# A change to a kernel

A Trainium2 kernel in raw Bass. Each change is traced through the code before it is run; then its result is given, and at the end why.

## The inputs

From the reference program:

~~~python
kernel_name = 'mk_flamingo_gated_d2_seqx_r8_96cc16'
~~~

The reference program's inputs, by name, type and shape:

~~~text
x: float32 [32, 64, 128]
ctx_1024: float32 [32, 64, 128]
mask_BxS2_bk0: bool [32, 64]
g_xattn: float32 [2]
g_ffn: float32 [2]
L0_xattn_ln_x_w: float32 [128]
L0_xattn_ln_x_b: float32 [128]
L0_xattn_ln_l_w: float32 [128]
L0_xattn_ln_l_b: float32 [128]
L0_xattn_Wq: float32 [128, 512]
L0_xattn_Wkv: float32 [128, 1024]
L0_xattn_q_scale: float32 [64]
L0_xattn_k_scale: float32 [64]
L0_xattn_Wo: float32 [512, 128]
L0_xattn_ln_o_w: float32 [128]
L0_xattn_ln_o_b: float32 [128]
L0_ffn_gate_w: float32 [16, 128]
L0_ffn_Wg: float32 [16, 256, 128]
L0_ffn_Wu: float32 [16, 256, 128]
L0_ffn_Wd: float32 [16, 128, 256]
L0_ffn_Ws_g: float32 [256, 128]
L0_ffn_Ws_u: float32 [256, 128]
L0_ffn_Ws_d: float32 [128, 256]
L1_xattn_wq_w: float32 [128, 128]
L1_xattn_wq_b: float32 [128]
L1_xattn_wk_w: float32 [128, 128]
L1_xattn_wk_b: float32 [128]
L1_xattn_wv_w: float32 [128, 128]
L1_xattn_wv_b: float32 [128]
L1_xattn_wo_w: float32 [128, 128]
L1_xattn_wo_b: float32 [128]
L1_ffn_w1: float32 [512, 128]
L1_ffn_b1: float32 [512]
L1_ffn_w2: float32 [128, 512]
L1_ffn_b2: float32 [128]
L1_ffn_gamma: float32 [128]
L1_ffn_beta: float32 [128]
~~~

## The kernel

This version passes the check below. Parts that the changes do not touch are left out, as marked.

~~~python
from contextlib import ExitStack
import concourse.bass as bass
from concourse import mybir
ALU = mybir.AluOpType
ACT = mybir.ActivationFunctionType
AX = mybir.AxisListType
F32 = mybir.dt.float32
BF16 = mybir.dt.bfloat16
U8 = mybir.dt.uint8
U32 = mybir.dt.uint32
P = 128
STOP = "D"
def wait(eng, sem, count):
    if isinstance(count, int) and count <= 0:
        return
    eng.wait_ge(sem, count)
class Steps:
    def __init__(self, eng, sem, base=0):
        self.eng, self.sem, self.base, self.n = eng, sem, base, 0
    def __call__(self, ins):
        self.n += 1
        ins.then_inc(self.sem, 1)
        self.eng.wait_ge(self.sem, self.base + self.n)
def pipelined(eng, tiles, front, back, both=None):
    if both is None:
        def both(t, tp):
            front(t + 1, 1 - tp)
            back(t, tp)
    front(0, 0)
    both(0, 0)
    both(1, 1)
    with eng.Fori(1, (tiles - 2) // 2) as j:
        both(2 * j, 0)
        both(2 * j + 1, 1)
    both(tiles - 2, 0)
    back(tiles - 1, 1)
# ... lines 37 to 48 left out
def build(nc, x, ctx, mask, g_xattn, g_ffn, ln_x_w, ln_x_b, ln_l_w, ln_l_b, Wq, Wkv, q_scale, k_scale, Wo,
          ln_o_w, ln_o_b, gate_w, Wg, Wu, Wd, Ws_g, Ws_u, Ws_d, wq_w, wq_b, wk_w, wk_b, wv_w, wv_b,
          wo_w, wo_b, w1, b1, w2, b2, gamma, beta, out):
    B, S, D = x.shape
    NT = B * S // P
    E = Wg.shape[0]
    CAP = S * 2 // E
    FE = Wg.shape[1]
    INNER = Wq.shape[1]
    DH0 = q_scale.shape[0]
    H0 = INNER // DH0
    HP = H0 // 2
    FF = w1.shape[0]
    EPS = 1e-5
    MAGIC = 1.5 * 2.0 ** 23
# ... lines 64 to 67 left out
    with ExitStack() as whole:
        def sb(name, shape, dt=F32, at=whole):
            return at.enter_context(nc.sbuf_tensor(name, shape, dt))
        def sem(name, at=whole):
            return at.enter_context(nc.semaphore(name))
        xs = sb("xs", [P, NT, D])
        cs = sb("cs", [P, NT, D])
        mean = sb("mean", [P, 2, NT])
        rstd = sb("rstd", [P, 2, NT])
        stats = sb("stats", [P, 2, NT, 6])
        neghalf = sb("neghalf", [P, 2 * NT])
        ident = sb("ident", [P, P])
# ... lines 80 to 82 left out
        tokid = sb("tokid", [P, 1])
        quad = sb("quad", [P, 4])
        halves = sb("halves", [E, 2, P], BF16)
# ... lines 86 to 95 left out
        gw_t = sb("gw_t", [P, E])
# ... lines 97 to 102 left out
        with ExitStack() as ph, nc.Block() as block:
# ... lines 104 to 125 left out
            def _(sp):
                for c in range(4):
                    n = NT // 4
                    sp.dma_start(xs[:, c * n:(c + 1) * n, :], x_tiles[:, c * n:(c + 1) * n, :]).then_inc(x_in[c], 16)
# ... lines 130 to 145 left out
            def _(act):
# ... lines 147 to 158 left out
                for i, v in enumerate((ln_o_w, ln_o_b, wo_b, b2, gamma, beta)):
                    act.dma_start(rows[:, i, :], v.rearrange("(o d) -> o d", o=1).to_broadcast([P, D])).then_inc(small_in, 16)
                act.dma_start(b1row[:], b1.rearrange("(o d) -> o d", o=1).to_broadcast([P, FF])).then_inc(small_in, 16)
                for i, v in enumerate((g_xattn, g_ffn)):
                    act.dma_start(gin[:, 2 * i:2 * i + 2], v.rearrange("(o d) -> o d", o=1).to_broadcast([P, 2])).then_inc(small_in, 16)
# ... lines 164 to 267 left out
        with ExitStack() as moe:
            x_tok = sb("x_tok", [P, E, NT, 2, CAP], at=moe)
            eo_T = sb("eo_T", [P, B, E, CAP], at=moe)
            sel_w = sb("sel_w", [P, NT, E * CAP], at=moe)
            xnT_all = sb("xnT_all", [P, NT, P], at=moe)
# ... lines 273 to 281 left out
def store(nc, o_tiles, xs):
    with nc.semaphore("stored") as stored, nc.Block() as block:
        @block.sync
        def _(sp):
            sp.dma_start(o_tiles, xs[:]).then_inc(stored, 16)
            sp.wait_ge(stored, 16)
def attention_0(nc, v):
    xs, cs, mean, rstd, stats, neghalf, ident = (v[n] for n in "xs cs mean rstd stats neghalf ident".split())
    cols, rows, wq_a, wkv_a, wo_a, maskbias, ones = (
        v[n] for n in "cols rows wq_a wkv_a wo_a maskbias ones".split())
    NT, D, S, INNER, H0, HP, DH0, EPS = (v[n] for n in "NT D S INNER H0 HP DH0 EPS".split())
    with ExitStack() as ph, nc.Block() as block:
        def sb(name, shape, dt=F32):
            return ph.enter_context(nc.sbuf_tensor("a0_" + name, shape, dt))
        def pb(name):
            return ph.enter_context(nc.psum_tensor("a0_" + name, [P, 512], F32))
        def sem(name):
            return ph.enter_context(nc.semaphore("a0_" + name))
        xn = sb("xn", [P, 2, 2, D])
# ... lines 301 to 309 left out
        mx = sb("mx", [P, 2, HP])
# ... lines 311 to 320 left out
        spare = sb("spare", [P, 1])
        p_q, p_k0, p_k1, p_v, p_tr, p_s, p_pT, p_o = (pb(n) for n in "q k0 k1 v tr s pT o".split())
        qk_bank = (p_q, p_k0, p_k1)
        vproj_done = sem("vproj_done")
        zeroed, xn_ready, xT_done, kvT_ready, proj_done, squared, reduced, normed, scaled, v_ready = (
            sem(n) for n in ("zeroed", "xn_ready", "xT_done", "kvT_ready", "proj_done", "squared", "reduced",
                             "normed", "scaled", "v_ready"))
        turned, turned_out, scored, shifted, exped, pT_done, prT_ready, mixed, att_ready, attT_done, attT_ready = (
            sem(n) for n in ("turned", "turned_out", "scored", "shifted", "exped", "pT_done", "prT_ready", "mixed",
                             "att_ready", "attT_done", "attT_ready"))
        y_done, y_stats, y_rstd, y_read, xb_ready, y_chain, x_new, maxed, inverted = (
            sem(n) for n in ("y_done", "y_stats", "y_rstd", "y_read", "xb_ready", "y_chain", "x_new",
# ... lines 333 to 335 left out
        def _(pool):
# ... lines 337 to 342 left out
            def out_norm(t, tp):
                nc.gpsimd.tensor_tensor(xb[:, tp, :], xs[:, t, :], rows[:, 1, :], ALU.add).then_inc(xb_ready, 1)
                pool.wait_ge(y_stats, t + 1)
                nc.gpsimd.tensor_tensor(yr[:, tp, :], ymv[:, tp, 1:2], neghalf[:, 0:1], ALU.pow).then_inc(y_rstd, 1)
            def turn(s, sp):
                if exists(s, NT):
                    inverse_norm(s, sp, 0)
                    inverse_norm(s, sp, 1)
                if exists(s - 2, NT):
                    out_norm(s - 2, sp)
                if exists(s, NT):
                    inverse_norm(s, sp, 2)
            turns(pool, NT, turn, FIRST, LAST)
        @block.tensor
        def _(pe):
            pe.wait_ge(v["wa_in"], 16 * 6)
            def xT(t, tp):
                pe.wait_ge(xn_ready, t + 1)
                wait(pe, turned_out, 4 * (t - 1))
                nc.tensor.transpose(p_tr[:, 0:P], xn[:, tp, 0, :], ident[:])
                nc.tensor.transpose(p_tr[:, P:2 * P], xn[:, tp, 1, :], ident[:]).then_inc(xT_done, 1)
# ... lines 364 to 384 left out
            def scores(t, tp, b):
                pe.wait_ge(turned_out, 4 * t + 3 + b)
                wait(pe, shifted, 2 * t + b)
# ... lines 388 to 426 left out
            def turn(s, sp):
# ... lines 428 to 464 left out
        def _(act):
            def affine(t, tp):
                act.wait_ge(xT_done, t + 1)
# ... lines 468 to 494 left out
            def exp(t, b):
                act.wait_ge(shifted, 2 * t + b + 1)
                nc.scalar.activation(pr[:, b], pr[:, b], ACT.Exp).then_inc(exped, 1)
            def probs_out(t, b):
                act.wait_ge(pT_done, 2 * t + b + 1)
                wait(act, mixed, 2 * (t - 1) + b + 1)
                nc.scalar.copy(prT[:, b].rearrange("p h k -> p (h k)"), p_pT[:]).then_inc(prT_ready, 1)
            def att_out(t, tp, b):
                act.wait_ge(attT_done, 2 * t + b + 1)
                wait(act, y_done, t)
                nc.scalar.copy(attT[:, tp, :, :, b, :],
                               p_o[:, 0:HP // 2 * P].rearrange("p (j a s) -> p j a s", j=HP // 2, a=2)).then_inc(attT_ready, 1)
            def turn(s, sp):
# ... lines 508 to 537 left out
            turns(act, NT, turn, FIRST, LAST)
        @block.vector
        def _(dve):
            def normalise(t, tp):
                wait(dve, xT_done, t - 1)
                nc.vector.tensor_scalar(xn[:, tp, 0, :], cs[:, t, :], mean[:, 0, bass.ds(t, 1)], rstd[:, 0, bass.ds(t, 1)],
                                        ALU.subtract, ALU.mult)
                nc.vector.tensor_scalar(xn[:, tp, 1, :], xs[:, t, :], mean[:, 1, bass.ds(t, 1)], rstd[:, 1, bass.ds(t, 1)],
                                        ALU.subtract, ALU.mult).then_inc(xn_ready, 1)
            def reduce(t, tp, i):
                dve.wait_ge(squared, 3 * t + i + 1)
                wait(dve, normed, 3 * (t - 2) + i + 1)
                nc.vector.tensor_reduce(ssq[:, tp, i, :], sq[:, (3 * tp + i) % 2, :].rearrange("p (h d) -> p h d", h=H0),
                                        AX.X, ALU.add).then_inc(reduced, 1)
            def scale(t, tp, i):
# ... lines 553 to 559 left out
                nc.vector.scalar_tensor_tensor(dst.rearrange("p (h d) -> p h d", h=H0),
                                               rn[:, tp, i, :].unsqueeze(2).to_broadcast([P, H0, DH0]), 1e12,
# ... lines 562 to 564 left out
            def shift(t, b):
                dve.wait_ge(scored, 2 * t + b + 1)
                nc.vector.tensor_reduce(mx[:, b, :], s3, AX.X, ALU.max).then_inc(maxed, 1)
                dve.wait_ge(maxed, 2 * t + b + 1)
                wait(dve, pT_done, 2 * (t - 1) + b + 1)
                nc.vector.tensor_tensor(pr[:, b], s3, mx[:, b, :].unsqueeze(2).to_broadcast([P, HP, P]),
                                        ALU.subtract).then_inc(shifted, 1)
            def attend(t, b):
                dve.wait_ge(mixed, 2 * t + b + 1)
                o3 = p_o[:, 0:HP * (DH0 + 1)].rearrange("p (h d) -> p h d", h=HP)
                nc.vector.reciprocal(rsum[:, b, :], o3[:, :, DH0]).then_inc(inverted, 1)
                dve.wait_ge(inverted, 2 * t + b + 1)
                wait(dve, attT_done, 2 * (t - 1) + b + 1)
                nc.vector.tensor_tensor(att[:, b], o3[:, :, 0:DH0],
                                        rsum[:, b, :].unsqueeze(2).to_broadcast([P, HP, DH0]),
                                        ALU.mult).then_inc(att_ready, 1)
            def read_output(t, tp):
                dve.wait_ge(y_done, t + 1)
                y = Steps(dve, y_chain, 2 * t)
                y(nc.vector.bn_stats(yst[:, tp, :], p_o[:, 0:D]))
                nc.vector.memset(spare[:], 0.0)
                y(nc.vector.bn_aggr(ymv[:, tp, :], yst[:, tp, :]))
                nc.vector.tensor_scalar(ymv[:, tp, 1:2], ymv[:, tp, 1:2], EPS, None, ALU.add).then_inc(y_stats, 1)
                nc.vector.scalar_tensor_tensor(yw[:, tp, :], p_o[:, 0:D], ymv[:, tp, 0:1], rows[:, 0, :],
                                               ALU.subtract, ALU.mult).then_inc(y_read, 1)
            def write_output(t, tp):
# ... lines 591 to 593 left out
                nc.vector.scalar_tensor_tensor(xs[:, t, :], yw[:, tp, :], yr[:, tp, :], xb[:, tp, :],
                                               ALU.mult, ALU.add).then_inc(x_new, 1)
            def next_stats(t):
                dve.wait_ge(x_new, t + 1)
                nc.vector.bn_stats(stats[:, 1, t, :], xs[:, t, :])
            def turn(s, sp):
                now, back, tail = exists(s, NT), exists(s - 1, NT), exists(s - 2, NT)
                if tail:
                    attend(s - 2, 1)
                if exists(s + 1, NT):
                    normalise(s + 1, 1 - sp)
                if now:
                    reduce(s, sp, 0)
                if back:
                    shift(s - 1, 0)
                if now:
                    reduce(s, sp, 1)
                    scale(s, sp, 0)
                if tail:
                    read_output(s - 2, sp)
                if back:
                    shift(s - 1, 1)
                if now:
                    scale(s, sp, 1)
                    reduce(s, sp, 2)
                if tail:
                    write_output(s - 2, sp)
                if back:
                    attend(s - 1, 0)
                if now:
                    scale(s, sp, 2)
                if tail:
                    next_stats(s - 2)
            turns(dve, NT, turn, FIRST, LAST)
def finish_stats(nc, dve, step, stats, mean, rstd, tmp, D, EPS):
    m_sum, m_dif, var = tmp[:, :, 0], tmp[:, :, 1], tmp[:, :, 2]
    step(nc.vector.tensor_tensor(m_sum, stats[:, 1, :, 1], stats[:, 1, :, 4], ALU.add))
    step(nc.vector.tensor_tensor(m_dif, stats[:, 1, :, 1], stats[:, 1, :, 4], ALU.subtract))
    step(nc.vector.tensor_scalar(mean[:, 1, :], m_sum, 0.5, None, ALU.mult))
    step(nc.vector.scalar_tensor_tensor(m_dif, m_dif, 0.25, m_dif, ALU.mult, ALU.mult))
    step(nc.vector.tensor_tensor(var, stats[:, 1, :, 2], stats[:, 1, :, 5], ALU.add))
    step(nc.vector.scalar_tensor_tensor(var, var, 1.0 / D, m_dif, ALU.mult, ALU.add))
    return nc.vector.tensor_scalar(rstd[:, 1, :], var, EPS, None, ALU.add)
# ... lines 637 to 644 stand in the diff
        def pb(name):
            return ph.enter_context(nc.psum_tensor("r_" + name, [P, 512], F32))
# ... lines 647 to 786 stand in the diff
    N = B * CAP
    with ExitStack() as ph, nc.Block() as block:
        def sb(name, shape, dt=F32):
            return ph.enter_context(nc.sbuf_tensor("e_" + name, shape, dt))
        def pb(name):
            return ph.enter_context(nc.psum_tensor("e_" + name, [P, 512], F32))
        def sem(name):
            return ph.enter_context(nc.semaphore("e_" + name))
        w_nat = sb("w_nat", [P, 2, 6, P])
        w_T = sb("w_T", [P, 2, 6, P])
        hg = sb("hg", [P, 2, 2 * N])
        h = sb("h", [P, 2, 2 * N])
        p_w0, p_w1, p_g0, p_g1, p_u0, p_u1, p_e0, p_e1 = (pb(n) for n in "w0 w1 g0 g1 u0 u1 e0 e1".split())
        p_g, p_u, p_e = (p_g0, p_g1), (p_u0, p_u1), (p_e0, p_e1)
        w_in = (sem("w_in0"), sem("w_in1"))
        turned, wT_gu, wT_d, gate_done, up_done, act_done, h_ready, down_done, out_ready = (
            sem(n) for n in ("turned", "wT_gu", "wT_d", "gate_done", "up_done", "act_done", "h_ready", "down_done",
                             "out_ready"))
        @block.sync
        def _(sp):
            def load(e, ep, n):
                wait(sp, turned, 2 * (e - 1))
                sp.dma_start(w_nat[:, ep, 0:2, :], Wg[e].rearrange("(c p) d -> p c d", p=P)).then_inc(w_in[ep], 16)
                sp.dma_start(w_nat[:, ep, 2:4, :], Wu[e].rearrange("(c p) d -> p c d", p=P)).then_inc(w_in[ep], 16)
                sp.dma_start(w_nat[:, ep, 4:6, :], Wd[e].rearrange("d (c f) -> d c f", f=P)).then_inc(w_in[ep], 16)
            load(0, 0, 0)
            load(1, 1, 0)
            with sp.Fori(1, E // 2) as j:
                load(2 * j, 0, j)
                load(2 * j + 1, 1, j)
        @block.tensor
        def _(pe):
            def turn(e, ep, turns):
                pe.wait_ge(w_in[ep], 48 * (turns + 1))
                wait(pe, wT_gu, e)
                for i in range(4):
                    last = nc.tensor.transpose(p_w0[:, i * P:(i + 1) * P], w_nat[:, ep, i, :], ident[:])
                last.then_inc(turned, 1)
                wait(pe, wT_d, e)
                for i in range(2):
                    last = nc.tensor.transpose(p_w1[:, i * P:(i + 1) * P], w_nat[:, ep, 4 + i, :], ident[:])
                last.then_inc(turned, 1)
            def up(e, ep):
                pe.wait_ge(wT_gu, e + 1)
                tokens = x_tok[:, e].rearrange("p t b c -> p (t b c)")
                wait(pe, act_done, e - 1)
                for i in range(2):
                    last = nc.tensor.matmul(p_g[ep][:, i * N:(i + 1) * N], w_T[:, ep, i, :], tokens,
# ... lines 835 to 849 left out
            def both(e, ep, turns):
                turn(e + 1, 1 - ep, turns)
                down(e, ep)
                up(e + 1, 1 - ep)
            turn(0, 0, 0)
            up(0, 0)
            both(0, 0, 0)
            both(1, 1, 1)
            with pe.Fori(1, E // 2 - 1) as j:
                both(2 * j, 0, j)
                both(2 * j + 1, 1, j + 1)
            both(E - 2, 0, E // 2 - 1)
            down(E - 1, 1)
        @block.scalar
        def _(act):
            def front(e, ep):
                act.wait_ge(turned, 2 * e + 1)
                wait(act, up_done, e - 1)
                nc.scalar.copy(w_T[:, ep, 0:4, :].rearrange("p i k -> p (i k)"), p_w0[:]).then_inc(wT_gu, 1)
            def gelu(e, ep):
                act.wait_ge(gate_done, e + 1)
                wait(act, h_ready, e - 1)
                nc.scalar.activation(hg[:, ep, :], p_g[ep][:], ACT.Gelu).then_inc(act_done, 1)
            pipelined(act, E, lambda e, ep: (front(e, ep), gelu(e, ep)), lambda e, ep: None)
        @block.vector
        def _(dve):
            def front(e, ep):
                dve.wait_ge(turned, 2 * e + 2)
                wait(dve, down_done, e - 1)
                nc.vector.tensor_copy(w_T[:, ep, 4:6, :].rearrange("p i k -> p (i k)"), p_w1[:, 0:2 * P]).then_inc(wT_d, 1)
# ... lines 880 to 884 left out
            def back(e, ep):
                dve.wait_ge(down_done, e + 1)
                nc.vector.tensor_copy(eo_T[:, :, e, :], p_e[ep][:, 0:N].rearrange("p (b c) -> p b c", c=CAP))\
                    .then_inc(out_ready, 1)
            def both(e, ep):
                front(e + 1, 1 - ep)
                back(e, ep)
                product(e + 1, 1 - ep)
            pipelined(dve, E, lambda e, ep: (front(e, ep), product(e, ep)), back, both)
def combine(nc, v):
    xs, stats, ident, gates, ws_t = (v[n] for n in "xs stats ident gates ws_t".split())
    eo_T, sel_w, xnT_all = (v[n] for n in "eo_T sel_w xnT_all".split())
    NT, D, S, E, CAP = (v[n] for n in "NT D S E CAP".split())
    with ExitStack() as ph, nc.Block() as block:
        def sb(name, shape, dt=F32):
            return ph.enter_context(nc.sbuf_tensor("c_" + name, shape, dt))
        def pb(name):
            return ph.enter_context(nc.psum_tensor("c_" + name, [P, 512], F32))
        def sem(name):
            return ph.enter_context(nc.semaphore("c_" + name))
# ... lines 905 to 908 left out
        p_t0, p_t1, p_h0, p_h1, p_y0, p_y1 = (pb(n) for n in "t0 t1 h0 h1 y0 y1".split())
        p_t, p_h, p_y = (p_t0, p_t1), (p_h0, p_h1), (p_y0, p_y1)
        stage_ready, turn_done, turn_ready, up_done, act_done, h_ready, y_done, x_new = (
            sem(n) for n in ("stage_ready", "turn_done", "turn_ready", "up_done", "act_done", "h_ready", "y_done", "x_new"))
        @block.gpsimd
        def _(pool):
            def stage(t, tp):
                wait(pool, turn_done, t - 1)
                nc.gpsimd.tensor_copy(staged[:, tp, 0:2, :],
                                      eo_T[:, bass.ds(2 * t, 2), :, :].rearrange("p b e c -> p b (e c)"))
                nc.gpsimd.tensor_copy(staged[:, tp, 2, :], sel_w[:, t, :]).then_inc(stage_ready, 1)
            pipelined(pool, NT, stage, lambda t, tp: None)
        @block.tensor
        def _(pe):
            def front(t, tp):
                pe.wait_ge(stage_ready, t + 1)
                wait(pe, turn_ready, t - 1)
                for i in range(3):
                    last = nc.tensor.transpose(p_t[tp][:, i * P:(i + 1) * P], staged[:, tp, i, :], ident[:])
                last.then_inc(turn_done, 1)
                wait(pe, h_ready, t - 1)
                for i in range(4):
                    last = nc.tensor.matmul(p_h[tp][:, i * P:(i + 1) * P], ws_t[:, i, :], xnT_all[:, t, :],
                                            start=True, stop=True)
                last.then_inc(up_done, 1)
            def back(t, tp):
                pe.wait_ge(h_ready, t + 1)
                pe.wait_ge(turn_ready, t + 1)
                wait(pe, x_new, t - 1)
                for i in range(2):
                    nc.tensor.matmul(p_y[tp][:, 0:D], h[:, tp, i, :], ws_t[:, 4 + i, :], start=(i == 0), stop=False,
                                     skip_group_check=True)
                for b in range(2):
                    last = nc.tensor.matmul(p_y[tp][b * S:(b + 1) * S, 0:D], turned[:, tp, 2, b * S:(b + 1) * S],
                                            turned[:, tp, b, :], start=False, stop=True, skip_group_check=True)
                last.then_inc(y_done, 1)
            pipelined(pe, NT, front, back)
        @block.scalar
        def _(act):
            def front(t, tp):
                act.wait_ge(turn_done, t + 1)
                wait(act, y_done, t - 1)
                nc.scalar.copy(turned[:, tp].rearrange("p i k -> p (i k)"), p_t[tp][:, 0:3 * P]).then_inc(turn_ready, 1)
                act.wait_ge(up_done, t + 1)
                wait(act, h_ready, t - 1)
                nc.scalar.activation(hg[:, tp, :], p_h[tp][:, 0:2 * P], ACT.Gelu).then_inc(act_done, 1)
            pipelined(act, NT, front, lambda t, tp: None)
        @block.vector
        def _(dve):
            def front(t, tp):
                dve.wait_ge(act_done, t + 1)
                wait(dve, y_done, t - 1)
                nc.vector.tensor_tensor(h[:, tp].rearrange("p i k -> p (i k)"), hg[:, tp, :], p_h[tp][:, 2 * P:4 * P],
                                        ALU.mult).then_inc(h_ready, 1)
            def back(t, tp):
                dve.wait_ge(y_done, t + 1)
                nc.vector.scalar_tensor_tensor(xs[:, t, :], p_y[tp][:, 0:D], gates[:, 2:3], xs[:, t, :],
                                               ALU.mult, ALU.add).then_inc(x_new, 1)
                dve.wait_ge(x_new, t + 1)
                nc.vector.bn_stats(stats[:, 1, t, :], xs[:, t, :])
            pipelined(dve, NT, front, back)
def attention_1(nc, v):
    xs, cs, mean, rstd, stats, neghalf, ident, quad = (
        v[n] for n in "xs cs mean rstd stats neghalf ident quad".split())
    cols, rows, w_c = (v[n] for n in "cols rows w_c".split())
    NT, D, S, EPS = (v[n] for n in "NT D S EPS".split())
    G, DH = 4, 8
    HP = 2 * G
    with ExitStack() as ph, nc.Block() as block:
        def sb(name, shape, dt=F32):
            return ph.enter_context(nc.sbuf_tensor("a1_" + name, shape, dt))
        def pb(name, shape=(P, 512)):
            return ph.enter_context(nc.psum_tensor("a1_" + name, list(shape), F32))
        def sem(name):
            return ph.enter_context(nc.semaphore("a1_" + name))
        tmp = sb("tmp", [P, NT, 4])
        xn = sb("xn", [P, 2, 2, D])
# ... lines 986 to 990 left out
        mx = sb("mx", [P, 2, G, 4])
# ... lines 992 to 998 left out
        p_T, p_qv, p_pT, p_o = (pb(n) for n in "T qv pT o".split())
        WIDE = 4 * (DH + 1)
        (var_ready, norm_ready, chain, zeroed, c_ready, xn_ready, turned, turned_out, qkv_done, q_ready,
         k4_ready, v_ready, scored, maxed, shifted, exped, pT_done, prT_ready, mixed, inverse, att_ready, aT_done,
         oT_ready, y_done, xb_ready, x_new) = (
            sem(n) for n in ("var_ready", "norm_ready", "chain", "zeroed", "c_ready", "xn_ready", "turned",
# ... lines 1005 to 1009 left out
        def _(pool):
            pool.wait_ge(var_ready, 1)
            nc.gpsimd.tensor_tensor(rstd[:, 1, :], rstd[:, 1, :], neghalf[:, 0:NT], ALU.pow).then_inc(norm_ready, 1)
            def stage(t, tp):
                wait(pool, turned, t - 1)
                nc.gpsimd.tensor_copy(xn[:, tp, 0, :], cs[:, t, :]).then_inc(c_ready, 1)
            def biased(t, tp):
                wait(pool, x_new, t - 1)
                nc.gpsimd.tensor_tensor(xb[:, tp, :], xs[:, t, :], rows[:, 2, :], ALU.add).then_inc(xb_ready, 1)
            def turn(s, sp):
                if exists(s + 2, NT):
                    stage(s + 2, sp)
                if exists(s - 1, NT):
                    biased(s - 1, 1 - sp)
            turns(pool, NT, turn, FIRST, LAST)
        @block.tensor
        def _(pe):
            def turn_over(t, tp):
                pe.wait_ge(c_ready, t + 1)
                pe.wait_ge(xn_ready, t + 1)
# ... lines 1030 to 1032 left out
                nc.tensor.transpose(p_T[:, P:2 * P], xn[:, tp, 1, :], ident[:]).then_inc(turned, 1)
# ... lines 1034 to 1043 left out
            def scores(t, tp, b):
                if b == 0:
                    pe.wait_ge(k4_ready, t + 1)
                    pe.wait_ge(q_ready, t + 1)
                    wait(pe, shifted, t)
# ... lines 1049 to 1071 left out
            def att_T(t, tp):
                pe.wait_ge(att_ready, t + 1)
                nc.tensor.transpose(p_o[:, 320:320 + P], att[:, tp, :], ident[:]).then_inc(aT_done, 1)
            def out_proj(t, tp):
                pe.wait_ge(oT_ready, t + 1)
                nc.tensor.matmul(p_o[:, 0:D], oT[:, tp, :], w_c[:, 3, :], start=True, stop=True).then_inc(y_done, 1)
            def turn(s, sp):
                now, back, tail, ahead = exists(s, NT), exists(s - 1, NT), exists(s - 2, NT), exists(s + 1, NT)
                if now:
                    scores(s, sp, 0)
                if tail:
                    att_T(s - 2, sp)
                if now:
                    scores(s, sp, 1)
                if back:
                    probs_T(s - 1, 1 - sp, 0)
                if tail:
                    out_proj(s - 2, sp)
                if ahead:
                    project(s + 1, 1 - sp)
                if back:
                    probs_T(s - 1, 1 - sp, 1)
                    mix(s - 1, 1 - sp, 0)
                if exists(s + 2, NT):
                    turn_over(s + 2, sp)
                if back:
                    mix(s - 1, 1 - sp, 1)
# ... lines 1099 to 1101 left out
        def _(act):
            def turn_out(t, tp):
                act.wait_ge(turned, t + 1)
                wait(act, qkv_done, t - 1)
                nc.scalar.copy(cT[:, tp], p_T[:, 0:P].rearrange("p (b s) -> p b s", b=2).unsqueeze(2)
                               .to_broadcast([P, 2, 2, S])).then_inc(turned_out, 1)
                nc.scalar.copy(xT[:, tp, :], p_T[:, P:2 * P]).then_inc(turned_out, 1)
            def queries_out(t, tp):
                act.wait_ge(qkv_done, t + 1)
                wait(act, scored, t - 1)
                nc.scalar.activation(q[:, tp].rearrange("p b s -> p (b s)"), p_qv[:, 0:P], ACT.Identity,
                                     bias=cols[:, 5:6]).then_inc(q_ready, 1)
            def values_out(t, tp):
                act.wait_ge(qkv_done, t + 1)
                wait(act, mixed, 2 * (t - 1))
                for b in range(2):
                    for a in range(2):
                        src = p_qv[a * S:(a + 1) * S, (1 + b) * P:(2 + b) * P].rearrange("p (n h e) -> p n h e", n=HP, h=2)
                        nc.scalar.copy(vals[a * S:(a + 1) * S, tp, :, b, a, 0:DH], src[:, :, a]).then_inc(v_ready, 1)
            def exp(t, tp):
                act.wait_ge(shifted, t + 1)
                flat = pr[:, tp].rearrange("p h s -> p (h s)")
                nc.scalar.activation(flat, flat, ACT.Exp).then_inc(exped, 1)
            def probs_out(t, b):
                act.wait_ge(pT_done, 2 * t + b + 1)
                wait(act, mixed, 2 * (t - 1) + b + 1)
                nc.scalar.copy(prT[:, b].rearrange("p i k -> p (i k)"), p_pT[:]).then_inc(prT_ready, 1)
            def att_out(t, tp):
                act.wait_ge(aT_done, t + 1)
                wait(act, y_done, t)
                nc.scalar.activation(oT[:, tp, :], p_o[:, 320:320 + P], ACT.Identity, bias=cols[:, 7:8]).then_inc(oT_ready, 1)
            def turn(s, sp):
                back, ahead = exists(s - 1, NT), exists(s + 1, NT)
                if exists(s - 2, NT):
                    att_out(s - 2, sp)
                if back:
                    probs_out(s - 1, 0)
                if ahead:
                    queries_out(s + 1, 1 - sp)
                if back:
                    probs_out(s - 1, 1)
                if ahead:
                    values_out(s + 1, 1 - sp)
                if exists(s + 2, NT):
                    turn_out(s + 2, sp)
                if exists(s, NT):
                    exp(s, sp)
# ... lines 1149 to 1151 left out
        def _(dve):
            finish_stats(nc, dve, Steps(dve, chain), stats, mean, rstd, tmp, D, EPS).then_inc(var_ready, 1)
# ... lines 1154 to 1158 left out
            dve.wait_ge(norm_ready, 1)
            s4 = p_s[:, :, 0:4 * S].rearrange("p g (i s) -> p g i s", s=S)
            def normalise(t, tp):
                wait(dve, turned, t - 1)
                nc.vector.tensor_scalar(xn[:, tp, 1, :], xs[:, t, :], mean[:, 1, bass.ds(t, 1)], rstd[:, 1, bass.ds(t, 1)],
                                        ALU.subtract, ALU.mult).then_inc(xn_ready, 1)
# ... lines 1165 to 1172 left out
            def row_max(t, tp):
                dve.wait_ge(scored, t + 1)
                nc.vector.tensor_reduce(mx[:, tp], s4, AX.X, ALU.max).then_inc(maxed, 1)
            def shift(t, tp):
                dve.wait_ge(maxed, t + 1)
                wait(dve, pT_done, 2 * (t - 1))
                nc.vector.tensor_tensor(pr[:, tp].rearrange("p (g h) s -> p g h s", g=G), s4,
                                        mx[:, tp].unsqueeze(3).to_broadcast([P, G, 4, S]),
                                        ALU.subtract).then_inc(shifted, 1)
# ... lines 1182 to 1195 left out
            def output(t, tp):
                dve.wait_ge(y_done, t + 1)
                dve.wait_ge(xb_ready, t + 1)
                nc.vector.tensor_tensor(xs[:, t, :], p_o[:, 0:D], xb[:, tp, :], ALU.add).then_inc(x_new, 1)
# ... lines 1200 to 1202 left out
            def turn(s, sp):
                now, tail = exists(s, NT), exists(s - 2, NT)
                if tail:
                    attend(s - 2, sp)
                if exists(s + 2, NT):
                    normalise(s + 2, sp)
                if now:
                    row_max(s, sp)
                if tail:
                    output(s - 2, sp)
                if exists(s + 1, NT):
                    keys(s + 1, 1 - sp)
                if now:
                    shift(s, sp)
                if tail:
                    next_stats(s - 2)
            turns(dve, NT, turn, FIRST, LAST)
def ffn_1(nc, v, o_tiles):
    xs, mean, rstd, stats, neghalf, identb = (v[n] for n in "xs mean rstd stats neghalf identb".split())
    gates, rows, b1row, w1_t, w2_t, wmean = (v[n] for n in "gates rows b1row w1_t w2_t wmean".split())
    NT, D, FF, EPS, MAGIC = (v[n] for n in "NT D FF EPS MAGIC".split())
    C = FF // P
    with ExitStack() as ph, nc.Block() as block:
        def sb(name, shape, dt=F32):
            return ph.enter_context(nc.sbuf_tensor("f_" + name, shape, dt))
        def pb(name, dt=F32, n=512):
            return ph.enter_context(nc.psum_tensor("f_" + name, [P, n], dt))
        def sem(name):
            return ph.enter_context(nc.semaphore("f_" + name))
# ... lines 1232 to 1246 left out
        (var_ready, norm_ready, chain, norm_chain, hq_ready, aT_done, aT_ready, up_done, hid_ready, gelu_done,
         quant_chain, gq_ready, bT_done, bT_ready, y_done, xb_ready, x_new, stored) = (
            sem(n) for n in ("var_ready", "norm_ready", "chain", "norm_chain", "hq_ready", "aT_done", "aT_ready",
# ... lines 1250 to 1252 left out
        def _(sp):
            with sp.Fori(0, NT) as t:
                sp.wait_ge(x_new, t + 1)
                sp.dma_start(o_tiles[:, t, :], xs[:, t, :]).then_inc(stored, 16)
            sp.wait_ge(stored, 16 * NT)
        @block.gpsimd
        def _(pool):
            pool.wait_ge(var_ready, 1)
            nc.gpsimd.tensor_tensor(rstd[:, 1, :], rstd[:, 1, :], neghalf[:, 0:NT], ALU.pow).then_inc(norm_ready, 1)
            def front(t, tp):
                wait(pool, x_new, t - 1)
                nc.gpsimd.tensor_tensor(xb[:, tp, :], xs[:, t, :], rows[:, 3, :], ALU.add).then_inc(xb_ready, 1)
            pipelined(pool, NT, front, lambda t, tp: None)
        @block.tensor
        def _(pe):
            def turn(t, tp):
                pe.wait_ge(hq_ready, t + 1)
                wait(pe, aT_ready, t - 1)
                nc.tensor.transpose(p_a[tp][:, 0:P], hq[:, tp, :], identb[:]).then_inc(aT_done, 1)
# ... lines 1272 to 1287 left out
            def both(t, tp):
                turn(t + 1, 1 - tp)
                turn_hidden(t, tp)
                up(t + 1, 1 - tp)
                down(t, tp)
# ... lines 1293 to 1295 left out
        def _(act):
            def front(t, tp):
                act.wait_ge(aT_done, t + 1)
                wait(act, up_done, t - 1)
                nc.scalar.copy(hT[:, tp, :], p_a[tp][:, 0:P]).then_inc(aT_ready, 1)
# ... lines 1301 to 1304 left out
            def back(t, tp):
                act.wait_ge(bT_done, t + 1)
                wait(act, y_done, t - 1)
                nc.scalar.copy(gT[:, tp].rearrange("p c k -> p (c k)"), p_b[tp][:, 0:FF]).then_inc(bT_ready, 1)
            def both(t, tp):
                front(t + 1, 1 - tp)
                back(t, tp)
                gelu(t + 1, 1 - tp)
            pipelined(act, NT, lambda t, tp: (front(t, tp), gelu(t, tp)), back, both)
        @block.vector
        def _(dve):
            step = Steps(dve, chain)
# ... lines 1317 to 1328 left out
            def norm(t, tp):
                step = Steps(dve, norm_chain, 8 * t)
# ... lines 1331 to 1351 left out
            def both(t, tp):
                norm(t + 1, 1 - tp)
                requantise(t, tp)
                hidden(t + 1, 1 - tp)
                output(t, tp)
# ... lines 1357 to 1384 left out
~~~

## The check

Each version is built for the chip and then run in the instruction-level simulator with its race detector on. The run must end, and the outputs must be finite and agree with the reference within bounds. A version can fail by a data race, a semaphore race, a deadlock, NaN or inf, wrong values, a read of memory that it has not written, or a refusal by the build. The simulator fills memory that was never written with NaN and refuses most reads of bytes that still belong to an earlier tile.

## Change 1, to the kernel above

~~~diff
--- before.py
+++ after.py
@@ -637,8 +637,10 @@
 def routing(nc, v):
     xs, mean, rstd, stats, neghalf, ident, tokid, gw_t = (
         v[n] for n in "xs mean rstd stats neghalf ident tokid gw_t".split())
-    x_tok, sel_w, xnT_all, halves = (v[n] for n in "x_tok sel_w xnT_all halves".split())
+    x_tok, sel_w, xnT_all = (v[n] for n in "x_tok sel_w xnT_all".split())
     NT, D, S, E, CAP, EPS = (v[n] for n in "NT D S E CAP EPS".split())
+    QT = 4
+    HT = P // E
     with ExitStack() as ph, nc.Block() as block:
         def sb(name, shape, dt=F32):
             return ph.enter_context(nc.sbuf_tensor("r_" + name, shape, dt))
@@ -647,140 +649,146 @@
         def sem(name):
             return ph.enter_context(nc.semaphore("r_" + name))
         tmp = sb("tmp", [P, NT, 4])
-        xn = sb("xn", [P, 2, D])
-        xnT = sb("xnT", [P, 2, P])
-        negmax = sb("negmax", [P, 2, 1])
-        ex = sb("ex", [P, 2, E])
-        esum = sb("esum", [P, 2, 1])
-        sc = sb("sc", [P, 2, E])
-        scT = sb("scT", [E, 2, P])
-        top = sb("top", [E, 2, 2, CAP])
-        idx = sb("idx", [E, 2, 2, CAP], U32)
-        idxf = sb("idxf", [E, 2, 2, CAP])
-        spread = sb("spread", [E, 2, 2, E, CAP], BF16)
-        spare = sb("spare", [P, 1])
-        sel = sb("sel", [P, 2, E * CAP])
-        p_T, p_L, p_sT, p_I, p_g0, p_g1 = (pb(n) for n in "T L sT I g0 g1".split())
-        p_g = (p_g0, p_g1)
-        (var_ready, norm_ready, chain, xn_ready, xT_done, xT_ready, xT_kept, logits_done, max_ready, exp_done,
-         sc_ready, scT_done, scT_ready, top_chain, spread_ready, index_done, sel_ready, sel_w_ready, gathered,
-         taken, inverse_ready) = (
-            sem(n) for n in ("var_ready", "norm_ready", "chain", "xn_ready", "xT_done", "xT_ready", "xT_kept",
-                             "logits_done", "max_ready", "exp_done", "sc_ready", "scT_done", "scT_ready",
-                             "top_chain", "spread_ready", "index_done", "sel_ready", "sel_w_ready", "gathered",
-                             "taken", "inverse_ready"))
+        xn = sb("xn", [P, NT, D])
+        ex = sb("ex", [P, NT, E])
+        mx = sb("mx", [P, NT])
+        esum = sb("esum", [P, NT])
+        sc = sb("sc", [P, NT, E])
+        scT = sb("scT", [P, 2, P])
+        top = sb("top", [P, 2, 2, CAP])
+        idx = sb("idx", [P, 2, 2, CAP], U32)
+        idxf = sb("idxf", [P, 2, 2, CAP])
+        own_e = sb("own_e", [P, E])
+        own_t = sb("own_t", [P, HT])
+        tile_ones = sb("tile_ones", [P, HT, S], BF16)
+        spread = sb("spread", [P, 2, 2, E * CAP], BF16)
+        sel = sb("sel", [P, 2, QT, E * CAP])
+        p_T = (pb("T0"), pb("T1"))
+        p_L, p_sT = pb("L"), pb("sT")
+        p_I = (pb("I0"), pb("I1"))
+        p_g = (pb("g0"), pb("g1"))
+        (var_ready, norm_ready, chain, xn_ready, xT_done, xT_ready, logits_done, shifted, exp_done, soft, sc_ready,
+         scT_done, scT_ready, choice, spread_ready, index_done, sel_ready, sel_w_ready, gathered, taken) = (
+            sem(n) for n in ("var_ready", "norm_ready", "chain", "xn_ready", "xT_done", "xT_ready", "logits_done",
+                             "shifted", "exp_done", "soft", "sc_ready", "scT_done", "scT_ready", "choice",
+                             "spread_ready", "index_done", "sel_ready", "sel_w_ready", "gathered", "taken"))
         @block.gpsimd
         def _(pool):
             pool.wait_ge(var_ready, 1)
             nc.gpsimd.tensor_tensor(rstd[:, 1, :], rstd[:, 1, :], neghalf[:, 0:NT], ALU.pow).then_inc(norm_ready, 1)
-            def keep(t, tp):
-                pool.wait_ge(xT_ready, t + 1)
-                nc.gpsimd.tensor_copy(xnT_all[:, t, :], xnT[:, tp, :]).then_inc(xT_kept, 1)
-            pipelined(pool, NT, keep, lambda t, tp: None)
+            for c in range(NT // QT):
+                pool.wait_ge(sel_ready, c + 1)
+                pool.wait_ge(sc_ready, 2)
+                nc.gpsimd.tensor_tensor(sel_w[:, c * QT:(c + 1) * QT, :].rearrange("p t (e c) -> p (t e) c", c=CAP),
+                                        sel[:, c % 2].rearrange("p t (e c) -> p (t e) c", c=CAP),
+                                        sc[:, c * QT:(c + 1) * QT, :].rearrange("p t e -> p (t e)").unsqueeze(2)
+                                        .to_broadcast([P, QT * E, CAP]), ALU.mult).then_inc(sel_w_ready, 1)
         @block.tensor
         def _(pe):
-            def front(t, tp):
-                pe.wait_ge(xn_ready, t + 1)
-                wait(pe, xT_ready, t)
-                nc.tensor.transpose(p_T[:, 0:P], xn[:, tp, :], ident[:]).then_inc(xT_done, 1)
-                pe.wait_ge(xT_ready, t + 1)
-                wait(pe, exp_done, t)
-                nc.tensor.matmul(p_L[:, 0:E], xnT[:, tp, :], gw_t[:], start=True, stop=True).then_inc(logits_done, 1)
-            def turn(t, tp):
-                pe.wait_ge(sc_ready, t + 1)
-                wait(pe, scT_ready, t)
-                nc.tensor.transpose(p_sT[0:E, 0:P], sc[:, tp, :], ident[:]).then_inc(scT_done, 1)
-            def gather(t, tp):
-                pe.wait_ge(spread_ready, t + 1)
-                wait(pe, sel_ready, t)
-                for b in range(2):
-                    last = nc.tensor.matmul(p_I[:, 0:E * CAP], halves[:, b, :],
-                                            spread[:, tp, b].rearrange("e f c -> e (f c)"),
-                                            start=(b == 0), stop=(b == 1))
+            def logits(c):
+                pe.wait_ge(xT_ready, c + 1)
+                for t in range(c * QT, (c + 1) * QT):
+                    last = nc.tensor.matmul(p_L[:, t * E:(t + 1) * E], xnT_all[:, t, :], gw_t[:], start=True, stop=True)
+                last.then_inc(logits_done, 1)
+            def indices(c):
+                pe.wait_ge(spread_ready, c * QT // HT + 1)
+                wait(pe, sel_ready, c - 1)
+                for i in range(QT):
+                    t = c * QT + i
+                    for b in range(2):
+                        last = nc.tensor.matmul(p_I[c % 2][b * S:(b + 1) * S, i * P:(i + 1) * P], tile_ones[:, t % HT, :],
+                                                spread[:, t // HT, b, :], start=True, stop=True)
                 last.then_inc(index_done, 1)
-                pe.wait_ge(sel_ready, t + 1)
-                for b in range(2):
-                    wait(pe, taken, 2 * t + b - 1 + (1 - b) * 0 if isinstance(t, int) and t == 0 else 2 * t)
-                    nc.tensor.matmul(p_g[b][:, 0:E * CAP], xn[b * S:(b + 1) * S, tp, :], sel[b * S:(b + 1) * S, tp, :],
-                                     start=True, stop=True).then_inc(gathered, 1)
-            def back(t, tp):
-                turn(t, tp)
-                gather(t, tp)
-            def both(t, tp):
-                turn(t, tp)
-                front(t + 1, 1 - tp)
-                gather(t, tp)
-            pipelined(pe, NT, front, back, both)
+            for c in range(NT // QT):
+                pe.wait_ge(xn_ready, c + 1)
+                wait(pe, xT_ready, c - 1)
+                for i in range(QT):
+                    last = nc.tensor.transpose(p_T[c % 2][:, i * P:(i + 1) * P], xn[:, c * QT + i, :], ident[:])
+                last.then_inc(xT_done, 1)
+                if c > 0:
+                    logits(c - 1)
+            logits(NT // QT - 1)
+            for h in range(2):
+                pe.wait_ge(sc_ready, h + 1)
+                nc.tensor.transpose(p_sT[:, h * P:(h + 1) * P],
+                                    sc[:, h * HT:(h + 1) * HT, :].rearrange("p t e -> p (t e)"), ident[:]).then_inc(scT_done, 1)
+                wait(pe, scT_ready, h + 1)
+            indices(0)
+            for c in range(NT // QT):
+                if c + 1 < NT // QT:
+                    indices(c + 1)
+                pe.wait_ge(sel_ready, c + 1)
+                for i in range(QT):
+                    wait(pe, taken, 2 * c + i // 2 - 1)
+                    for b in range(2):
+                        last = nc.tensor.matmul(p_g[i // 2][:, (i % 2 * 2 + b) * P:(i % 2 * 2 + b + 1) * P],
+                                                xn[b * S:(b + 1) * S, c * QT + i, :],
+                                                sel[b * S:(b + 1) * S, c % 2, i, :], start=True, stop=True)
+                    if i % 2 == 1:
+                        last.then_inc(gathered, 1)
         @block.scalar
         def _(act):
-            def front(t, tp):
-                act.wait_ge(xT_done, t + 1)
-                wait(act, logits_done, t - 1)
-                wait(act, xT_kept, t - 1)
-                nc.scalar.copy(xnT[:, tp, :], p_T[:, 0:P]).then_inc(xT_ready, 1)
-                act.wait_ge(max_ready, t + 1)
-                wait(act, sc_ready, t - 1)
-                nc.scalar.activation(ex[:, tp, :], p_L[:, 0:E], ACT.Exp, bias=negmax[:, tp, :],
-                                     accum_out=esum[:, tp, :]).then_inc(exp_done, 1)
-            def back(t, tp):
-                act.wait_ge(scT_done, t + 1)
-                wait(act, spread_ready, t - 1)
-                nc.scalar.copy(scT[:, tp, :], p_sT[0:E, 0:P]).then_inc(scT_ready, 1)
-            def both(t, tp):
-                back(t, tp)
-                front(t + 1, 1 - tp)
-            pipelined(act, NT, front, back, both)
+            for c in range(NT // QT):
+                act.wait_ge(xT_done, c + 1)
+                nc.scalar.copy(xnT_all[:, c * QT:(c + 1) * QT, :].rearrange("p t k -> p (t k)"), p_T[c % 2][:]).then_inc(xT_ready, 1)
+            act.wait_ge(shifted, 1)
+            nc.scalar.activation(ex[:], ex[:], ACT.Exp).then_inc(exp_done, 1)
+            for h in range(2):
+                act.wait_ge(scT_done, h + 1)
+                nc.scalar.copy(scT[:, h, :], p_sT[:, h * P:(h + 1) * P]).then_inc(scT_ready, 1)
+            for n in range(NT // 2):
+                act.wait_ge(gathered, n + 1)
+                nc.scalar.copy(x_tok[:, :, 2 * n:2 * n + 2, :, :].rearrange("p e t b c -> p e (t b) c"),
+                               p_g[n % 2][:].rearrange("p (n e c) -> p e n c", n=4, e=E)).then_inc(taken, 1)
         @block.vector
         def _(dve):
+            def choose(h):
+                dve.wait_ge(scT_ready, h + 1)
+                step = Steps(dve, choice, 3 * h)
+                for b in range(2):
+                    last = nc.vector.max(top[:, h, b, :], scT[:, h, b * S:(b + 1) * S])
+                step(last)
+                for b in range(2):
+                    last = nc.vector.max_index(idx[:, h, b, :], top[:, h, b, :], scT[:, h, b * S:(b + 1) * S])
+                step(last)
+                step(nc.vector.tensor_copy(idxf[:, h], idx[:, h]))
+                for b in range(2):
+                    last = nc.vector.tensor_tensor(spread[:, h, b, :].rearrange("p (e c) -> p e c", c=CAP),
+                                                   own_e[:].unsqueeze(2).to_broadcast([P, E, CAP]),
+                                                   idxf[:, h, b, :].unsqueeze(1).to_broadcast([P, E, CAP]), ALU.mult)
+                last.then_inc(spread_ready, 1)
             finish_stats(nc, dve, Steps(dve, chain), stats, mean, rstd, tmp, D, EPS).then_inc(var_ready, 1)
+            ident_te = ident[:].rearrange("p (t e) -> p t e", e=E)
+            nc.vector.tensor_reduce(own_e[:], ident[:].rearrange("p (t e) -> p e t", e=E), AX.X, ALU.add)
+            nc.vector.tensor_reduce(own_t[:], ident_te, AX.X, ALU.add).then_inc(soft, 1)
+            dve.wait_ge(soft, 1)
+            nc.vector.tensor_copy(tile_ones[:], own_t[:].unsqueeze(2).to_broadcast([P, HT, S]))
             dve.wait_ge(norm_ready, 1)
-            def front(t, tp):
-                wait(dve, gathered, 2 * (t - 1))
-                nc.vector.tensor_scalar(xn[:, tp, :], xs[:, t, :], mean[:, 1, bass.ds(t, 1)], rstd[:, 1, bass.ds(t, 1)],
-                                        ALU.subtract, ALU.mult).then_inc(xn_ready, 1)
-                dve.wait_ge(logits_done, t + 1)
-                nc.vector.tensor_reduce(negmax[:, tp, :], p_L[:, 0:E], AX.X, ALU.max, negate=True).then_inc(max_ready, 1)
-                dve.wait_ge(exp_done, t + 1)
-                nc.vector.reciprocal(esum[:, tp, :], esum[:, tp, :]).then_inc(inverse_ready, 1)
-                dve.wait_ge(inverse_ready, t + 1)
-                nc.vector.tensor_scalar(sc[:, tp, :], ex[:, tp, :], esum[:, tp, :], None, ALU.mult).then_inc(sc_ready, 1)
-            def choose(t, tp):
-                dve.wait_ge(scT_ready, t + 1)
-                nc.vector.memset(spare[:], 0.0)
-                step = Steps(dve, top_chain, 4 * t)
-                for b in range(2):
-                    last = nc.vector.max(top[:, tp, b, :], scT[:, tp, b * S:(b + 1) * S])
-                step(last)
-                nc.vector.memset(spare[:], 0.0)
-                for b in range(2):
-                    last = nc.vector.max_index(idx[:, tp, b, :], top[:, tp, b, :], scT[:, tp, b * S:(b + 1) * S])
-                step(last)
-                step(nc.vector.tensor_copy(idxf[:, tp], idx[:, tp]))
-                for b in range(2):
-                    last = nc.vector.tensor_tensor(spread[:, tp, b], ident[0:E, 0:E].unsqueeze(2).to_broadcast([E, E, CAP]),
-                                                   idxf[:, tp, b, :].unsqueeze(1).to_broadcast([E, E, CAP]), ALU.mult)
-                    if b == 0:
-                        step(last)
-                last.then_inc(spread_ready, 1)
-            def select(t, tp):
-                dve.wait_ge(index_done, t + 1)
-                nc.vector.tensor_scalar(sel[:, tp, :], p_I[:, 0:E * CAP], tokid[:], None, ALU.is_equal).then_inc(sel_ready, 1)
-                dve.wait_ge(sel_ready, t + 1)
-                nc.vector.tensor_tensor(sel_w[:, t, :].rearrange("p (e c) -> p e c", c=CAP),
-                                        sel[:, tp, :].rearrange("p (e c) -> p e c", c=CAP),
-                                        sc[:, tp, :].unsqueeze(2).to_broadcast([P, E, CAP]), ALU.mult).then_inc(sel_w_ready, 1)
-                for b in range(2):
-                    dve.wait_ge(gathered, 2 * t + b + 1)
-                    nc.vector.tensor_copy(x_tok[:, :, t, b, :],
-                                          p_g[b][:, 0:E * CAP].rearrange("p (e c) -> p e c", c=CAP)).then_inc(taken, 1)
-            def back(t, tp):
-                choose(t, tp)
-                select(t, tp)
-            def both(t, tp):
-                choose(t, tp)
-                front(t + 1, 1 - tp)
-                select(t, tp)
-            pipelined(dve, NT, front, back, both)
+            for c in range(NT // QT):
+                for t in range(c * QT, (c + 1) * QT):
+                    last = nc.vector.tensor_scalar(xn[:, t, :], xs[:, t, :], mean[:, 1, t:t + 1], rstd[:, 1, t:t + 1],
+                                                   ALU.subtract, ALU.mult)
+                last.then_inc(xn_ready, 1)
+            step = Steps(dve, soft, 1)
+            dve.wait_ge(logits_done, NT // QT)
+            lg = p_L[:, 0:NT * E].rearrange("p (t e) -> p t e", e=E)
+            step(nc.vector.tensor_reduce(mx[:], lg, AX.X, ALU.max))
+            nc.vector.tensor_tensor(ex[:], lg, mx[:].unsqueeze(2).to_broadcast([P, NT, E]), ALU.subtract).then_inc(shifted, 1)
+            dve.wait_ge(exp_done, 1)
+            step(nc.vector.tensor_reduce(esum[:], ex[:], AX.X, ALU.add))
+            step(nc.vector.reciprocal(esum[:], esum[:]))
+            for h in range(2):
+                r = slice(h * HT, (h + 1) * HT)
+                nc.vector.tensor_tensor(sc[:, r, :], ex[:, r, :], esum[:, r].unsqueeze(2).to_broadcast([P, HT, E]),
+                                        ALU.mult).then_inc(sc_ready, 1)
+            for h in range(2):
+                choose(h)
+            for c in range(NT // QT):
+                dve.wait_ge(index_done, c + 1)
+                wait(dve, gathered, 2 * (c - 1))
+                wait(dve, sel_w_ready, c - 1)
+                nc.vector.tensor_scalar(sel[:, c % 2].rearrange("p t k -> p (t k)"), p_I[c % 2][:], tokid[:], None,
+                                        ALU.is_equal).then_inc(sel_ready, 1)
 def experts(nc, v):
     ident, x_tok, eo_T, Wg, Wu, Wd = (v[n] for n in "ident x_tok eo_T Wg Wu Wd".split())
     NT, E, CAP, B = (v[n] for n in "NT E CAP B".split())
~~~

### Trace

1. The diff, hunk by hunk.
- Hunk 1: `halves` is no longer unpacked; `QT = 4`, `HT = P // E`.
- Hunk 2, buffers: `xn`, `ex`, `sc` hold all NT tiles; new `mx`, `own_e`, `own_t`, `tile_ones`; `spread`, `scT`, `top`, `idx` on 128 partitions; `sel` is [P, 2, QT, E*CAP]. PSUM: two `p_T`, `p_L`, `p_sT`, two `p_I`, two `p_g`.
- Pool: `keep` goes, the `sel_w` product arrives.
- PE: transposes, logits, score transposes, `indices`, gather matmuls into `p_g[i // 2]`.
- ACT: evacuates `p_T`, `p_sT` and now `p_g`.
- DVE: batched normalise, softmax, `choose`, `sel`.

2. Sizes. `p_L[:, 0:NT * E]` must fit 512 columns, and two halves of HT tiles must make NT. In `combine`, `staged[:, tp, 2, :]` is transposed as 128 columns and holds `sel_w[:, t, :]`, so E*CAP = 128. Two batches per tile give S = 64, CAP = 128/E, and `max` yields 8 values, so CAP = 8, E = 16, HT = 8, NT = 16, four chunks. NT*E = 256 fits. PSUM banks: 2+1+1+2+2 = 8 of 8. SBUF growth per partition: `xn` 8 KiB, `sel` 4 KiB, `sc`, `ex`, `scT`, `tile_ones`, `spread` about 1 KiB each; small.

3. `p_T`. PE chunk c writes `p_T[c % 2]` after `wait(pe, xT_ready, c - 1)`. Chunk 2 reuses bank 0 after xT_ready >= 1, ACT's copy of chunk 0; chunk 3 needs >= 2. ACT reads after `xT_done >= c + 1`. `xnT_all` is read by `logits(c)` after `xT_ready >= c + 1`. Both directions are ordered.

4. `p_L`. Sixteen single matmuls write disjoint 16-column ranges with `start=True, stop=True`; nothing accumulates. DVE first reads after `dve.wait_ge(logits_done, NT // QT)`, value 4, the last increment. Only DVE reads the bank now, since ACT works on `ex` in SBUF.

5. `soft` counts. The `own_t` reduce gives 1; `Steps(dve, soft, 1)` then waits for 2, 3, 4 after `mx`, `esum`, reciprocal. Each read-after-write on DVE has its wait; `shifted` and `exp_done` order `ex` to ACT and back. `own_e` carries no increment itself, but precedes `own_t` on the FIFO DVE queue and many waited instructions lie before its reader in `choose`. `tile_ones` is written before the instructions that raise `spread_ready`, on which `indices` waits.

6. Does `p_sT` collide? h = 0: transpose into columns 0:128, then `wait(pe, scT_ready, h + 1)` holds PE until ACT's copy completes. h = 1 writes 128:256 only after that, and ACT reads after scT_done >= 2. That wait closes it.

7. Values of the selection. `scT` partition p = t*16 + e, column = token row. `own_e[p, e]` is 1 where p % 16 = e, `own_t[p, t]` where p // 16 = t. `tile_ones[:, t % HT, :]` as lhsT (64 columns) sums over the 16 partitions of tile t, giving idx[e, c] on each of 64 output partitions at b*64. Indices below 64 are exact in bf16. `choice` bases 0 and 3 match three steps per call. The contents of `tokid` are left out.

8. `p_I`. `indices(c)` waits `spread_ready >= c*4//8 + 1`: 1, 1, 2, 2, matching halves t // 8. Reuse: `indices(2)` waits sel_ready >= 1, the DVE read of bank 0; `indices(3)` waits >= 2. The two b matmuls share K = 128 and differ in output partitions: column tiles, on separate quadrants. DVE reads `p_I[c % 2]` while PE may write the other bank only.

9. `sel`. Writing slot c % 2 at c = 2 waits `gathered >= 2` (both gather groups of chunk 0) and `sel_w_ready >= 1`; c = 3 waits 4 and 2. Pool reads after `sel_ready >= c + 1` and `sc_ready >= 2`. No cycle: PE's `indices(c+1)` needs sel_ready >= c, which needs gathered >= 2(c-2), already issued.

10. `p_g` against ACT. Group n = 2c + i // 2 uses bank n % 2 = i // 2. `wait(pe, taken, 2 * c + i // 2 - 1)` asks taken >= n - 1, meaning group n - 2, the last user of the bank, has been copied. c = 0: waits -1 and 0, skipped, first use; c = 1, i = 0: taken >= 1; c = 3, i = 2: n = 7, taken >= 6. ACT reads after `gathered >= n + 1`, 8 groups in all. Cross-engine access is ordered.

11. Are the PE writes inside one `p_g` bank ordered with each other? For i = 0:
- b = 0: lhsT `xn[0:64, t, :]`, rhs `sel[0:64, ...]`, output `p_g[0][:, 0:128]`.
- b = 1: lhsT `xn[64:128, t, :]`, rhs `sel[64:128, ...]`, output `p_g[0][:, 128:256]`.

The Trainium skill's page "TensorE: Matmul & The Clock Gate" states that the row tile follows the operands' start partition and that matmuls in distinct row groups run concurrently. These are K = 64 tiles at rows 0 and 64. Both outputs span all 128 partitions (M = D = 128), so they share all four quadrants of one bank.

12. What stands between them? The `for b in range(2)` loop has no wait; `gathered` is incremented only at i odd and PE never waits on it. The `taken` wait concerns ACT and is skipped at c = 0. The Trainium skill's page "PSUM — Partial Sum Buffer" says different row tiles may not access one bank at the same time, that software must synchronise them, and that two such writes into one bank and quadrant raise the collision error; disjoint columns do not help. The old code wrote `p_g[b]`, one bank per row tile, and the change removes that separation. In-order completion does not prevent overlap. The conflict arises at c = 0, i = 0.

13. Remaining places. The ACT copy maps source column (n e c), n = (i % 2)*2 + b, to `x_tok` (t b): consistent, shapes [P, 16, 4, 8]. The Pool product has SBUF operands only, shapes [P, 64, 8].

14. Weighing. Counts, indices and cross-engine waits hold, and no deadlock or unwritten read appears. The one fault is the pair of row-tile matmuls in one `p_g` bank, unsynchronised on every schedule from the first gather. The forecast is a PSUM bank conflict reported as a race; a refusal at build for the same pair, or a pass if queue order is accepted, are the lesser possibilities.

Verdict before the run: it fails with a data race (chance of passing: 17 in 100).

### Result

The version failed with a data race.

~~~text
PsumBankConflict: PSUM bank conflict (core 0): PE WRITE(r_g0) and the earlier PE WRITE(r_g0) both use PSUM bank 6, partitions 0-31, and nothing orders them: the earlier instruction is PE instruction #1047 and engine PE is only synchronized with PE instructions through #1038. PSUM collision: two Tensor Engine matmuls from different row tiles (stationary operands at SBUF partitions 0 and 64, tiling mode 64x128) write the same PSUM bank quadrant (partitions 0-127 and 0-127) without ordering. The PE array runs different row tiles of one tiling mode concurrently; on trn2 this is NRT error 1004 (PSUM_COLLISION) at 4 or more fp32 columns per matmul and silently wrong sums at 1-2 columns.
Prior Instruction I-1952 :  PE Matmult wait:S[r_sel_ready]>=1 out=[dt.float32@r_g0_set:[[512, 128], [1, 128]]] in=[dt.float32@r_sel_set:[[1024, 64], [1, 128]], dt.float32@r_xn_set:[[2048, 64], [1, 128]]] start_tensor_calc=True stop_tensor_calc=True tile_size=(64, 128) tile_position=(0, 0) 
Current Instruction I-1953 :  PE Matmult out=[dt.float32@r_g0_set+128:[[512, 128], [1, 128]]] in=[dt.float32@r_sel_set+65536:[[1024, 64], [1, 128]], dt.float32@r_xn_set+131072:[[2048, 64], [1, 128]]] start_tensor_calc=True stop_tensor_calc=True tile_size=(64, 128) tile_position=(64, 0) 
~~~

## Trying a fix

Steps 11 and 12 found this. I-1952 and I-1953 are the gather matmuls for b = 0 and b = 1 at c = 0, i = 0: stationary xn at partitions 0 and 64, both writing r_g0, bank 6, from columns 0 and 128, unordered.

~~~diff
--- before.py
+++ after.py
@@ -719,12 +719,11 @@
                     indices(c + 1)
                 pe.wait_ge(sel_ready, c + 1)
-                for i in range(QT):
-                    wait(pe, taken, 2 * c + i // 2 - 1)
-                    for b in range(2):
-                        last = nc.tensor.matmul(p_g[i // 2][:, (i % 2 * 2 + b) * P:(i % 2 * 2 + b + 1) * P],
+                for b in range(2):
+                    wait(pe, taken, 2 * c + b - 1)
+                    for i in range(QT):
+                        last = nc.tensor.matmul(p_g[b][:, i * P:(i + 1) * P],
                                                 xn[b * S:(b + 1) * S, c * QT + i, :],
                                                 sel[b * S:(b + 1) * S, c % 2, i, :], start=True, stop=True)
-                    if i % 2 == 1:
-                        last.then_inc(gathered, 1)
+                    last.then_inc(gathered, 1)
         @block.scalar
         def _(act):
@@ -739,6 +738,6 @@
             for n in range(NT // 2):
                 act.wait_ge(gathered, n + 1)
-                nc.scalar.copy(x_tok[:, :, 2 * n:2 * n + 2, :, :].rearrange("p e t b c -> p e (t b) c"),
-                               p_g[n % 2][:].rearrange("p (n e c) -> p e n c", n=4, e=E)).then_inc(taken, 1)
+                nc.scalar.copy(x_tok[:, :, n // 2 * QT:(n // 2 + 1) * QT, n % 2, :],
+                               p_g[n % 2][:].rearrange("p (t e c) -> p e t c", t=QT, e=E)).then_inc(taken, 1)
         @block.vector
         def _(dve):
~~~

Each bank now belongs to one row tile: p_g[0] to rows 0 to 63, p_g[1] to rows 64 to 127. Group n = 2c + b still waits for taken >= n - 1, and gathered still rises twice per chunk, so the sel reuse counts hold. ACT copies four tiles of one b, shape [P, 16, 4, 8] on both sides. No buffer grows. The remaining risk is a wrong value or race that the first stop hid. Chance of passing: 88 in 100.

The patched version passed the check.

The patched version was not run on a chip. The run confirms that one bank per row tile clears the conflict and that the new `x_tok` copy gives right values. The patch cures the fault. It gives up the alternation of row tiles: all four b = 0 matmuls of a chunk now come before the b = 1 ones, so row tiles can overlap only where the groups meet. The printed code shows no second place to mend.

## Why change 1 failed

The rule comes from the Trainium skill's page "PSUM — Partial Sum Buffer": different row tiles may not access one bank at the same time, and software must synchronise them. The kernel before the change was protected by `p_g[b]`, one bank per row tile.

A run on the chip would go wrong too: that page reports error 1004 at 4 or more fp32 columns, and these matmuls write 128 (not run).

The trace in hindsight. Steps 11 and 12 decided it. Step 2 is false in one point, without bearing on the verdict: it gives the new sizes as growth. Against the old buffers `xn` grows by 7 KiB and `sel` by 3 KiB per partition, and `scT` and `spread` do not grow, since the old [E, ...] tiles took the same bytes on each partition. Step 2 took CAP = 8 from `max` yielding 8 values and M = D = 128 went underived; the printed strides 2048 for `r_xn` and 1024 for `r_sel` agree with NT = 16, D = 128 and E*CAP = 128. Step 7 left `tokid` open as left out; the patched version passed with it unchanged. The result settles step 14's doubts: the build accepted the pair and queue order did not count as ordering.

To carry over. When a change packs several matmul outputs into one PSUM bank, check the start partitions of their operands: matmuls from different row tiles of one tiling mode that write the same quadrants need separate banks, or a wait or an explicit drain between them, even at disjoint columns.
